# A change to a kernel

A Trainium2 kernel in raw Bass. Each change is traced through the code before it is run; then its result is given, and at the end why.

## The reference

~~~python
import numpy as np
import jax
import jax.numpy as jnp
def _softmax(x, axis=-1):
    return jax.nn.softmax(x, axis=axis)
def _gelu(x):
    return jax.nn.gelu(x, approximate=True)
def _silu(x):
    return jax.nn.silu(x)
def _sigmoid(x):
    return jax.nn.sigmoid(x)
def _layernorm(x, axis=-1, eps=1e-05):
    m = jnp.mean(x, axis=axis, keepdims=True)
    v = jnp.var(x, axis=axis, keepdims=True)
    return (x - m) / jnp.sqrt(v + eps)
def _scatter_add(tgt, idx, src, axis=0):
    return tgt.at[idx].add(src)
def _segment_sum(src, seg, n):
    return jax.ops.segment_sum(src, seg, n)
kernel_name = 'mk_gnn_resnorm_d2_gnn_r8_15daa0'
def setup_inputs(seed: int=0):
    np.random.seed(seed)
    _w = jnp.asarray
    def _rec_inputs():
        import jax
        import jax.numpy as jnp
        _gk = jax.random.key(seed)
        x = -0.0002117 + 1 * jax.random.normal(jax.random.fold_in(_gk, 1), (12500, 256), jnp.float32)
        src = jax.random.randint(jax.random.fold_in(_gk, 2), (200000,), 0, 12500, jnp.int32)
        dst = jax.random.randint(jax.random.fold_in(_gk, 3), (200000,), 0, 12500, jnp.int32)
        _o = jnp.argsort(dst, stable=True)
        src = src[_o]
        dst = dst[_o]
        edge_weight = jax.random.uniform(jax.random.fold_in(_gk, 12), (200000,), jnp.float32, 0.0, 0.999998)
        return (x, src, dst, edge_weight)
    x, src, dst, edge_weight = _rec_inputs()
    def _L0_gnn_setup():
        import jax, jax.numpy as jnp
        import numpy as np
        N, D_DIM, K, R = (12500, 256, 4, 16)
        E_RAND = 200000
        ETA, LAM, C = (0.5, 0.1, 0.5)
        key = jax.random.key(seed)
        k1, k2, k3, k4 = jax.random.split(key, 4)
        Z = jax.random.normal(k1, (N, D_DIM), jnp.float32)
        U = jax.random.normal(k2, (K, D_DIM, R), jnp.float32) / np.float32(np.sqrt(D_DIM))
        Dmat = jax.random.normal(k3, (D_DIM, D_DIM), jnp.float32) / np.float32(np.sqrt(D_DIM))
        head_w = jnp.ones((K,), jnp.float32) / K
        rnd = jax.random.randint(k4, (2, E_RAND), 0, N)
        loops = jnp.stack([jnp.arange(N), jnp.arange(N)])
        edge_index = jnp.concatenate([rnd, loops], axis=1)
        return {'Z': Z, 'U': U, 'Dmat': Dmat, 'head_w': head_w, 'edge_index': edge_index}
    _L0_gnn_all = _L0_gnn_setup()
    _L0_gnn_in = {k: v for k, v in _L0_gnn_all.items() if k in ('U', 'Dmat', 'head_w')}
    del _L0_gnn_all
    def _L1_gnn_setup():
        import jax, jax.numpy as jnp
        import numpy as np
        N = 12500
        E = 37500
        D = 256
        def _mean_aggregate(x, edge_index, num_nodes):
            src, dst = (edge_index[0], edge_index[1])
            msgs = x[src]
            summed = jax.ops.segment_sum(msgs, dst, num_segments=num_nodes)
            counts = jax.ops.segment_sum(jnp.ones((edge_index.shape[1],), x.dtype), dst, num_segments=num_nodes)
            return summed / jnp.maximum(counts, 1.0)[:, None]
        key = jax.random.key(seed)
        k1, k2, k3, k4, k5, k6 = jax.random.split(key, 6)
        x = jax.random.normal(k1, (N, D), dtype=jnp.float32)
        edge_index = jax.random.randint(k2, (2, E), 0, N, dtype=jnp.int64)
        edge_weight = jax.random.uniform(k3, (E,), dtype=jnp.float32)
        lim = 1.0 / np.sqrt(D)
        W_l = jax.random.uniform(k4, (D, D), dtype=jnp.float32, minval=-lim, maxval=lim)
        b_l = jax.random.uniform(k5, (D,), dtype=jnp.float32, minval=-lim, maxval=lim)
        W_r = jax.random.uniform(k6, (D, D), dtype=jnp.float32, minval=-lim, maxval=lim)
        return {'x': x, 'edge_index': edge_index, 'edge_weight': edge_weight, 'W_l': W_l, 'b_l': b_l, 'W_r': W_r}
    _L1_gnn_all = _L1_gnn_setup()
    _L1_gnn_in = {k: v for k, v in _L1_gnn_all.items() if k in ('W_l', 'b_l', 'W_r')}
    del _L1_gnn_all
    return {'x': x, 'src': src, 'dst': dst, 'edge_weight': edge_weight, 'L0_gnn_U': _L0_gnn_in['U'], 'L0_gnn_Dmat': _L0_gnn_in['Dmat'], 'L0_gnn_head_w': _L0_gnn_in['head_w'], 'L1_gnn_W_l': _L1_gnn_in['W_l'], 'L1_gnn_b_l': _L1_gnn_in['b_l'], 'L1_gnn_W_r': _L1_gnn_in['W_r']}
def reference(x, src, dst, edge_weight, L0_gnn_U, L0_gnn_Dmat, L0_gnn_head_w, L1_gnn_W_l, L1_gnn_b_l, L1_gnn_W_r):
    import jax
    import jax.numpy as jnp
    def _L0_gnn_ref(Z, U, Dmat, head_w, edge_index):
        import jax, jax.numpy as jnp
        import numpy as np
        N, D_DIM, K, R = (12500, 256, 4, 16)
        E_RAND = 200000
        ETA, LAM, C = (0.5, 0.1, 0.5)
        src, dst = (edge_index[0], edge_index[1])
        scale = np.float32(np.sqrt(R))
        ZU = jnp.einsum('nd,kdr->knr', Z, U)
        zs = ZU[:, src, :]
        zd = ZU[:, dst, :]
        logits = (zs * zd).sum(-1) / scale
        seg_max = jax.vmap(lambda l: jax.ops.segment_max(l, dst, num_segments=N))(logits)
        exp_l = jnp.exp(logits - seg_max[:, dst])
        seg_sum = jax.vmap(lambda e: jax.ops.segment_sum(e, dst, num_segments=N))(exp_l)
        alpha = exp_l / (seg_sum[:, dst] + 1e-16)
        weighted = alpha[..., None] * zs
        agg = jax.vmap(lambda w_: jax.ops.segment_sum(w_, dst, num_segments=N))(weighted)
        w = jax.nn.softmax(head_w)
        ssa = jnp.einsum('k,knr,kdr->nd', w, agg, U)
        Z_half = (1.0 - C) * Z + C * ssa
        DZ = Z_half @ Dmat.T
        residual = Z_half - DZ @ Dmat
        grad_step = Z_half + ETA * (residual @ Dmat)
        return jax.nn.relu(grad_step - ETA * LAM)
    def _L1_gnn_ref(x, edge_index, edge_weight, W_l, b_l, W_r):
        import jax, jax.numpy as jnp
        import numpy as np
        N = 12500
        E = 37500
        D = 256
        def _mean_aggregate(x, edge_index, num_nodes):
            src, dst = (edge_index[0], edge_index[1])
            msgs = x[src]
            summed = jax.ops.segment_sum(msgs, dst, num_segments=num_nodes)
            counts = jax.ops.segment_sum(jnp.ones((edge_index.shape[1],), x.dtype), dst, num_segments=num_nodes)
            return summed / jnp.maximum(counts, 1.0)[:, None]
        h = x
        agg = _mean_aggregate(x, edge_index, x.shape[0])
        out = agg @ W_l.T + b_l
        out = out + x @ W_r.T
        out = jax.nn.relu(out)
        return out + h
    edge_index = jnp.stack([src, dst])
    x = _layernorm(x + _L0_gnn_ref(x, L0_gnn_U, L0_gnn_Dmat, L0_gnn_head_w, edge_index), axis=-1)
    x = _layernorm(x + _L1_gnn_ref(x, edge_index, edge_weight, L1_gnn_W_l, L1_gnn_b_l, L1_gnn_W_r), axis=-1)
    return x
_drawn_inputs = setup_inputs
def setup_inputs(seed=0):
    import zlib
    import numpy as np
    out = dict(_drawn_inputs(seed))
    spreads = {'L0_gnn_head_w': (0.25, 0.6)}
    factors = {'L0_gnn_U': 3.195, 'L1_gnn_b_l': 4.6}
    for name, (base, spread) in spreads.items():
        noise = np.random.default_rng([zlib.crc32(name.encode()), seed]).standard_normal(out[name].shape)
        drawn = base * np.exp(spread * noise) if base else spread * noise
        out[name] = jnp.asarray(drawn.astype(out[name].dtype))
    for name, factor in factors.items():
        out[name] = (out[name] * factor).astype(out[name].dtype)
    return out
~~~

## The kernel

This version passes the check below. Parts that the changes do not touch are left out, as marked.

~~~python
from contextlib import ExitStack
import concourse.bass as bass
from concourse import mybir
P = 128
ALU = mybir.AluOpType
ACT = mybir.ActivationFunctionType
AX_X = mybir.AxisListType.X
F32 = mybir.dt.float32
I32 = mybir.dt.int32
U32 = mybir.dt.uint32
ETA, LAM = 0.5, 0.1
STEP = ETA * LAM
# ... lines 13 to 18 stand in the diff
def rounds(engine, n, body):
    body(0)
    with engine.Fori(1, n) as i:
        body(i)
def gnn_kernel(nc, x, src, dst, U, Dmat, head_w, W_l, b_l, W_r, out):
    N, D = x.shape
    E, = src.shape
    H, _, R = U.shape
    F = H * R
    KD = D // P
    NB = -(-N // P)
    GB = 7
    NG = NB // GB
    GN = GB * P
    NQ = -(-GB // 2)
    PAIRS = [range(2 * q, min(2 * q + 2, GB)) for q in range(NQ)]
    NP = NB * P
    TAIL = N - (NB - 1) * P
    C = 34
    NCH = 46
    COLS = C * NCH
    EP = COLS * P
    ELAST = E - COLS * (P - 1)
# ... lines 42 to 56 stand in the diff
    own = [nc.dram_tensor(f"own{k}", (NP, D), F32, kind="Internal").ap() for k in range(2)]
    with ExitStack() as ctx:
        def sb(name, shape, dt=F32):
            return ctx.enter_context(nc.sbuf_tensor("sb_" + name, shape, dt))
        def bank(name, n=1):
            return ctx.enter_context(nc.psum_tensor("ps_" + name, [P, n * 512], F32))
        def sem(name):
            return ctx.enter_context(nc.semaphore(name))
        def sems(name, n):
            return [sem(f"{name}{i}") for i in range(n)]
# ... lines 67 to 69 left out
        def in_big(words):
            at[0] += words
            assert at[0] <= S1 * C * D
# ... lines 73 to 83 stand in the diff
        same, ends = (rows0_words[:, k * COLS:(k + 1) * COLS] for k in (1, 2))
        Wraw = in_big(2 * KD * D).rearrange("p (w k n) -> p w k n", w=2, k=KD)
        Dm = in_big(KD * D).rearrange("p (k n) -> p k n", k=KD)
        DtD = in_big(KD * D).rearrange("p (k n) -> p k n", k=KD)
# ... lines 88 to 99 left out
        found = hn[:, 0:NB * FW].bitcast(I32).rearrange("p (b j) -> p b j", j=FW)
        ng0 = [n.rearrange("p b f -> p (b f)")[:, 0:GB * ROW].rearrange("p (b f) -> p b f", f=ROW) for n in ng1]
        tileT = [sb(f"tileT{s}", [P, 4 * P]) for s in range(2)]
        src_i = sb("src_i", [P, COLS + LOOK], I32)
        keep = sb("keep", [P, COLS])
        scratch = sb("scratch", [P, 1536])
        ident = sb("ident", [P, P])
        shift = sb("shift", [P, P])
        wrap = sb("wrap", [P, P])
# ... lines 109 to 112 left out
        node = sb("node", [P, NB])
        part_i = sb("part_i", [P, 1], I32)
        part = sb("part", [P, 1])
        Uc = sb("Uc", [P, KD, F])
        M = sb("M", [P, KD, D])
        G = sb("G", [F, D])
        WT = sb("WT", [P, 2, KD, D])
# ... lines 120 to 131 stand in the diff
        degree = sb("degree", [P, NB])
        filled = sb("filled", [P, NB])
        inv = sb("inv", [P, NB])
        tmpn = sb("tmpn", [P, NB])
        last_i = sb("last_i", [P, NB + 2 * GB], I32)
        scat_i = sb("scat_i", [P, NB], I32)
# ... lines 138 to 158 left out
        T = [T0[:, :], E0[:, :]]
        O = [O0[:, :], V0[:, 0:512]]
        B = [V0[:, 512:1024], V0[:, 1024:1536]]
        Q = [V0[:, 1536:2048], V0[:, 2048:2560]]
        zd_full = V0[:, 0:C * F].rearrange("p (c f) -> p c f", f=F)
        at_small = C * F
        kp_ps = V0[:, at_small:at_small + C]
        kneg = V0[:, at_small + C:at_small + 2 * C]
        zcar = V0[:, at_small + 2 * C:at_small + 2 * C + F]
        zhead = V0[:, at_small + 2 * C + F:at_small + 2 * C + 2 * F]
        assert at_small + 2 * C + 2 * F <= 5 * 512
# ... lines 170 to 187 stand in the diff
        idx_ready = sems("idx_ready", 2); zs_gathered = sems("zs_gathered", 2)
        zd_loaded = sems("zd_loaded", 2); zd_used = sems("zd_used", 2)
        zd_filled = sem("zd_filled"); zcar_saved = sem("zcar_saved"); product_done = sem("product_done")
        kneg_done = sem("kneg_done"); kp_copied = sem("kp_copied"); mcar_done = sem("mcar_done"); max_done = sem("max_done")
        diff_done = sem("diff_done"); exp_done = sem("exp_done"); exp_sb_done = sem("exp_sb_done"); weights_read = sem("weights_read"); max_stored = sem("max_stored")
        restart_added = sem("restart_added"); weighted = sem("weighted")
        sums_done = sems("sums_done", 2); scar_saved = sem("scar_saved"); rows0_stored = sems("rows0_stored", 2)
        mend_pe = sem("mend_pe"); mend_dve = sem("mend_dve"); mend_act = sem("mend_act"); mend_dma = sem("mend_dma")
        zd_begun = sem("zd_begun"); head_made = sem("head_made"); sums_begun = sem("sums_begun")
        bg_loaded = sems("bg_loaded", 2); bg_turned = sems("bg_turned", 2); bg_copied = sems("bg_copied", 2)
        bg_made = sems("bg_made", 2); bg_out = sems("bg_out", 2); bg_done = sems("bg_done", 2)
        bg_stored = sems("bg_stored", 2)
        def slot_sems(name):
            return [sems(f"{name}{layer}_", 2) for layer in range(2)]
        n_gathered = slot_sems("n_gathered"); n_loaded = slot_sems("n_loaded"); n_stored = slot_sems("n_stored")
        agg_step = sem("agg_step"); n_idx = sems("n_idx", 2); n_scaled = sem("n_scaled"); n_turned = sems("n_turned", 2)
        n_copied = sems("n_copied", 2); n_made = sems("n_made", 2); n_taken = sems("n_taken", 2)
        n_summed = sems("n_summed", 2); n_stats = sems("n_stats", 2); n_mv = sems("n_mv", 2)
        n_std = sems("n_std", 2); n_inv = sems("n_inv", 2); n_rstd = sems("n_rstd", 2); n_normed = sems("n_normed", 2)
        idx1_ready = sems("idx1_ready", S1); r_gathered = [sems(f"r_gathered{k}_", S1) for k in range(2)]
# ... lines 208 to 214 stand in the diff
            return dram.rearrange("(p c) f -> p c f", p=P)[:, bass.ds(c * C, C), :]
        def blocks(dram, g, first_block, n):
            return dram[bass.ds((g * GB + first_block) * P, n * P), :].rearrange("(b p) f -> p b f", p=P)
        def node_group(dram, g):
# ... lines 219 to 256 stand in the diff
                             ).then_inc(done, 16)
            def load_x(i, s, rows=P):
                wait(sp, xg_used[s], i)
                load_group(xg[s], x, 2 * i + s, xg_loaded[s], rows)
            def store_zu(i, s):
                sp.wait_ge(zu_copied, 2 * i + s + 1)
                sp.dma_start(node_group(zu_rows, 2 * i + s), zu[:, bass.ds((2 * i + s) * GB, GB), :]
# ... lines 264 to 269 stand in the diff
                for s in range(2):
                    store_zu(i - 1, s)
# ... lines 272 to 276 left out
            def bg_load(layer, g, rows=P):
                wait(sp, bg_done[layer], g)
# ... lines 279 to 282 left out
            sp.wait_ge(z_scattered, 16 * NB)
            sp.wait_ge(zcar_loaded, 16)
# ... lines 285 to 291 stand in the diff
                load_zd(i)
                bg_store(0, i - 1)
# ... lines 294 to 343 left out
        def _(pool):
            pool.iota(node_i[:, :], pattern=[[P, NB]], base=0, channel_multiplier=1).then_inc(iotas_done, 1)
            pool.iota(part_i[:, :], pattern=[[0, 1]], base=0, channel_multiplier=COLS).then_inc(iotas_done, 1)
            pool.iota(scratch[:, 512:512 + GN].bitcast(I32), pattern=[[1, GN]], base=0, channel_multiplier=0
# ... lines 348 to 355 stand in the diff
            for m, base, step in ((ident, 0, -1), (shift, -1, -1)):
                pool.affine_select(out=m[:, :], in_=m[:, :], compare_op=ALU.not_equal, fill=1.0, base=base,
                                   pattern=[[step, P]], channel_multiplier=1).then_inc(consts_done, 1)
            pool.affine_select(out=wrap[:, :], in_=wrap[:, :], compare_op=ALU.not_equal, fill=1.0, base=P - 1,
                               pattern=[[-1, P]], channel_multiplier=P).then_inc(consts_done, 1)
            def gather(to, table, index, done, limit=None):
                more = {} if limit is None else dict(bounds_check=limit, oob_is_err=False)
# ... lines 363 to 372 stand in the diff
                pool.sem_inc(gate, 1)
                for j in range(C):
                    gather(zs[s][:, j, :], zu_rows, idx[s][:, j:j + 1], zs_gathered[s])
# ... lines 376 to 387 stand in the diff
                for s in range(2):
                    gather_zs(i, s)
            for s in range(2):
                pool.wait_ge(rows0_stored[s], 16 * (NCH // 2))
# ... lines 392 to 421 left out
            for s in range(S1):
                pool.wait_ge(r_stored[s], 32 * (NCH // S1 + (s < NCH % S1)))
# ... lines 424 to 426 left out
            pool.indirect_dma_start(rows1, bass.IndirectOffsetOnAxis(ap=end_i[:, 0:1].bitcast(U32), axis=0),
                                    got[:, :], None, bounds_check=EP - 1, oob_is_err=False
                                    ).then_inc(mend_dma, 16)
            pool.wait_ge(mend_dma, 64)
            node_gathers(1)
# ... lines 432 to 449 stand in the diff
                            pe.wait_ge(xg_loaded[s], 32 * (i + 1))
                        for j, b in enumerate(PAIRS[q]):
                            for k in range(KD):
                                mm = pe.transpose(T[n % 2][:, j * D + k * P:j * D + (k + 1) * P],
                                                  xg[s][:, b, k * P:(k + 1) * P], ident[:, :])
                        mm.then_inc(xt_made, 1)
                    if n > 0:
                        m, s, q = n - 1, (n - 1) // NQ, (n - 1) % NQ
                        if m == 0:
                            wait(pe, zu_copied, 2 * i)
                        pe.wait_ge(xt_copied, 2 * NQ * i + m + 1)
                        for j, b in enumerate(PAIRS[q]):
                            for k in range(KD):
                                mm = pe.matmul(B[s][:, b * F:(b + 1) * F],
                                               tileT[m % 2][:, j * D + k * P:j * D + (k + 1) * P], Uc[:, k, :],
# ... lines 465 to 473 stand in the diff
            pe.wait_ge(w_dve, 1)
            for m in range(KD):
                for k in range(KD):
                    mm = pe.matmul(O[1][:, m * D:(m + 1) * D], DtD[:, k, m * P:(m + 1) * P], Dm[:, k, :],
                                   start=(k == 0), stop=(k == KD - 1))
            mm.then_inc(w_pe, 1)
            for w in range(2):
                if w == 1:
                    pe.wait_ge(w_dve, 2)
                for k in range(KD):
                    for m in range(KD):
                        mm = pe.transpose(O[0][:, k * D + m * P:k * D + (m + 1) * P],
                                          Wraw[:, w, m, k * P:(k + 1) * P], ident[:, :])
                mm.then_inc(w_pe, 1)
            pe.wait_ge(w_dve, 6)
# ... lines 489 to 497 stand in the diff
                def body(g):
                    pe.wait_ge(bg_loaded[layer], 32 * (g + 1))
                    for b in range(GB + 1):
                        if b < GB:
                            wait(pe, bg_copied[layer], GB * g + max(b + 1 - depth, 0))
                            for k in range(KD):
                                mm = pe.transpose(T[b % depth][:, k * P:(k + 1) * P], xg[0][:, b, k * P:(k + 1) * P],
                                                  ident[:, :])
                            mm.then_inc(bg_turned[layer], 1)
# ... lines 507 to 565 left out
            mm = pe.transpose(T[0][:, KD * P:(KD + 1) * P], scratch[:, 512 + KD * P:512 + (KD + 1) * P], ident[:, :])
            mm.then_inc(mend_pe, 1)
            pe.wait_ge(mend_dve, DA + 7)
            for k in range(KD):
                mm = pe.transpose(T[1][:, k * P:(k + 1) * P], scratch[:, 1024 + k * (P + 1):1024 + k * (P + 1) + P],
                                  ident[:, :])
            mm.then_inc(mend_pe, 1)
# ... lines 573 to 590 stand in the diff
                    act.sem_inc(xg_used[s], 1)
                    act.wait_ge(zu_made, 2 * i + s + 1)
# ... lines 593 to 609 stand in the diff
                    if b < GB:
                        act.wait_ge(bg_turned[layer], GB * g + b + 1)
                        act.copy(tileT[b % 2][:, 0:KD * P], T[b % depth][:, 0:KD * P]).then_inc(bg_copied[layer], 1)
                    if b == 0:
                        wait(act, bg_stored[layer], 16 * g)
# ... lines 615 to 701 left out
        def _(dve):
            steps = [0]
            def done(ins, which=dve_step):
# ... lines 705 to 772 stand in the diff
            done(dve.scalar_tensor_tensor(out=ends, in0=same, scalar=OUT_OF_RANGE, in1=ends, op0=ALU.mult,
                                          op1=ALU.add))
            dve.tensor_reduce(keep_all[:, :], keep[:, :], AX_X, ALU.min)
            done(dve.tensor_reduce(endf[:, 0:1], ends, AX_X, ALU.min))
            done(dve.tensor_scalar(endf[:, 1:2], keep[:, 0:1], -1.0, -OUT_OF_RANGE, ALU.add, ALU.mult))
# ... lines 778 to 783 stand in the diff
            for w in range(2):
# ... lines 785 to 790 left out
            dve.wait_ge(consts_done, 6)
# ... lines 792 to 811 left out
            dve.tensor_scalar(G[0:F, :], O[1][0:F, 0:D], hws[:, 3:4], None, ALU.mult).then_inc(w_dve, 1)
            for to, times in ((M, 1.0), (WT[:, 1], 2.0)):
                for k in range(KD):
# ... lines 815 to 837 stand in the diff
            done(dve.tensor_copy(zcar, zcar0[:, :]))
            def edge_chunks(i):
                for s in range(2):
                    c = 2 * i + s
                    kp = keep[:, bass.ds(c * C, C)]
                    kp0 = keep[:, bass.ds(c * C, 1)]
# ... lines 844 to 855 stand in the diff
                    dve.wait_ge(zd_filled, c + 1)
                    dve.tensor_copy(zcar, zd_full[:, C - 1, :]).then_inc(zcar_saved, 1)
                    dve.wait_ge(zs_gathered[s], 16 * C * (i + 1))
                    dve.tensor_tensor(zd[s], zd_full, zs[s], ALU.mult).then_inc(product_done, 1)
# ... lines 860 to 1117 left out
~~~

## The check

Each version is built for the chip and then run in the instruction-level simulator with its race detector on. The run must end, and the outputs must be finite and agree with the reference within bounds. A version can fail by a data race, a semaphore race, a deadlock, NaN or inf, wrong values, a read of memory that it has not written, or a refusal by the build. The simulator fills memory that was never written with NaN and refuses most reads of bytes that still belong to an earlier tile.

## Change 1, to the kernel above

~~~diff
--- before.py
+++ after.py
@@ -13,6 +13,7 @@
 MIX = 0.5
 LOWEST = -1.0e38
 OUT_OF_RANGE = float(1 << 20)
+BF16 = mybir.dt.bfloat16
 def wait(engine, semaphore, count):
     if not isinstance(count, int) or count > 0:
         engine.wait_ge(semaphore, count)
@@ -42,15 +43,15 @@
     ROW = F + 2 * H
     FW = 64
     NF = E // FW
-    NK = -(-NF // FW)
-    FTAIL = NF - (NK - 1) * FW
+    FP = 125
+    FQ = NF // FP
     S1 = 3
     CA = 22
     LOOK = S1 * C
-    assert NG * GB == NB and NG % 2 == 0 and NCH % 2 == 0 and NG < NCH // S1 and 0 < ELAST <= COLS and NF * FW == E
+    assert FP * FQ == NF and FQ * FW <= C * F and NG * GB == NB and NG % 2 == 0 and NCH % 2 == 0 and NG < NCH // S1 and 0 < ELAST <= COLS and NF * FW == E
     assert E <= EP and D == 2 * P
     zu_rows = nc.dram_tensor("zu_rows", (NP, F), F32, kind="Internal").ap()
-    z_at_start = nc.dram_tensor("z_at_start", (EP, F), F32, kind="Internal").ap()
+    z_at_start = nc.dram_tensor("z_at_start", (EP + NP, F), F32, kind="Internal").ap()
     rows0 = nc.dram_tensor("rows0", (EP, ROW), F32, kind="Internal").ap()
     x1 = nc.dram_tensor("x1", (NP, D), F32, kind="Internal").ap()
     rows1 = nc.dram_tensor("rows1", (EP, D), F32, kind="Internal").ap()
@@ -73,11 +74,13 @@
             return big[:, at[0] - words:at[0]]
         regA = in_big(4 * C * F)
         dst_i = regA[:, 2 * C * F:2 * C * F + COLS + 2].bitcast(I32)
-        zero = sb("zero", [P, C * F // 4])
+        zero = sb("zero", [P, 1])
         zs = [regA[:, s * C * F:(s + 1) * C * F].rearrange("p (c f) -> p c f", f=F) for s in range(2)]
         zd = [regA[:, (2 + s) * C * F:(3 + s) * C * F].rearrange("p (c f) -> p c f", f=F) for s in range(2)]
         zu = in_big(NB * F).rearrange("p (b f) -> p b f", f=F)
-        onehot = [in_big(GN)[0:NK, :] for _ in range(2)]
+        fence = regA[0:FP, 3 * C * F:3 * C * F + FQ * FW].bitcast(I32).rearrange("p (c j) -> p c j", j=FW)
+        hot_lo = in_big(FQ * P // 2)[0:FP, :].bitcast(BF16).rearrange("p (c j) -> p c j", j=P)
+        hot_hi = in_big(FQ * NB // 2)[0:FP, :].bitcast(BF16).rearrange("p (c j) -> p c j", j=NB)
         rows0_words = in_big(2 * C * ROW)
         row0 = [rows0_words[:, s * C * ROW:(s + 1) * C * ROW].rearrange("p (c f) -> p c f", f=ROW) for s in range(2)]
         col_i = rows0_words[:, 0:COLS].bitcast(I32)
@@ -120,12 +123,12 @@
         bias = sb("bias", [1, D])
         hw = sb("hw", [F, 3, H])
         hws = sb("hws", [F, 4])
-        fence_i = sb("fence_i", [NK, FW + 2], I32)
-        fence = sb("fence", [NK, FW + 1])
-        lo = sb("lo", [NK, NG])
-        hi = sb("hi", [NK, NG])
+        digit = sb("digit", [FP, 2, FQ], I32)
+        below = sb("below", [P, P])
+        ones = sb("ones", [P, P])
+        hist = sb("hist", [P, NB])
+        hist_before = sb("hist_before", [P, NB])
         fcount = sb("fcount", [P, NB])
-        fbase = sb("fbase", [P, NB])
         frow = sb("frow", [P, NB])
         frow_i = sb("frow_i", [P, NB], I32)
         first = sb("first", [P, NB + 1])
@@ -170,18 +173,15 @@
         ex = E0[:, 0:2 * H * C].rearrange("p (a h c) -> p a h c", a=2, h=H)
         T_of = [t.rearrange("p (j f) -> p j f", f=D) for t in T + Q]
         O_of = [t.rearrange("p (j f) -> p j f", f=D) for t in O + B]
-        pads_set = sem("pads_set"); zero_set = sem("zero_set")
+        pads_set = sem("pads_set")
         fences_loaded = sem("fences_loaded"); edges_loaded = sem("edges_loaded")
-        weights_loaded = sem("weights_loaded"); iotas_done = sem("iotas_done"); consts_done = sem("consts_done")
-        zero_filled = sems("zero_filled", 2)
-        ZERO_EARLY = NG + 3
-        pads_fence = sem("pads_fence")
+        weights_loaded = sem("weights_loaded"); u_loaded = sem("u_loaded"); iotas_done = sem("iotas_done"); consts_done = sem("consts_done")
         xg_loaded = sems("xg_loaded", 2); xg_used = sems("xg_used", 2)
         xt_made = sem("xt_made"); xt_copied = sem("xt_copied"); zu_made = sem("zu_made"); zu_copied = sem("zu_copied")
         zu_stored = sem("zu_stored"); dve_step = sem("dve_step")
-        hot_made = sems("hot_made", 2); hot_used = sems("hot_used", 2); picked_used = sems("picked_used", 2)
-        hot_begun = sem("hot_begun"); compared = sem("compared"); counted = sem("counted")
-        row_step = sem("row_step"); rows_known = sem("rows_known"); found_rows = sem("found_rows")
+        hot_made = sem("hot_made"); hist_made = sem("hist_made"); hist_scanned = sem("hist_scanned")
+        rows_counted = sem("rows_counted"); row_step = sem("row_step"); rows_known = sem("rows_known")
+        found_rows = sems("found_rows", 2); zd_zeroed = sem("zd_zeroed")
         first_known = sem("first_known"); next_made = sem("next_made"); nodes_known = sem("nodes_known"); z_scattered = sem("z_scattered")
         zcar_loaded = sem("zcar_loaded")
         w_pe = sem("w_pe"); w_dve = sem("w_dve"); w_exp = sem("w_exp")
@@ -208,7 +208,7 @@
         keepc_made = sem("keepc_made"); col_summed = sem("col_summed")
         r_stored = sems("r_stored", S1); car1_saved = sem("car1_saved")
         DA = 15
-        NW = 9
+        NW = 5
         gate = sem("gate")
         block = ctx.enter_context(nc.Block())
         def edge_cols(dram, c):
@@ -219,38 +219,33 @@
             return blocks(dram, g, 0, GB)
         @block.sync
         def _(sp):
-            sp.wait_ge(pads_fence, 2)
-            every = dst[0:E:FW]
-            with nc.allow_non_contiguous_dma(reason="one word of every 64"):
-                sp.dma_start(fence_i[0:NK - 1, 0:FW], every[0:(NK - 1) * FW].rearrange("(k j) -> k j", j=FW)
+            for a, b in ((0, 112), (112, FP)):
+                sp.dma_start(fence[a:b], dst[a * FQ * FW:b * FQ * FW].rearrange("(p c j) -> p c j", c=FQ, j=FW)
                              ).then_inc(fences_loaded, 16)
-                sp.dma_start(fence_i[NK - 1:NK, 0:FTAIL], every[(NK - 1) * FW:NF].rearrange("(k j) -> k j", k=1)
-                             ).then_inc(fences_loaded, 16)
-                sp.dma_start(fence_i[0:NK - 1, FW + 1:FW + 2],
-                             dst[FW * FW:FW * FW * (NK - 1) + 1:FW * FW].rearrange("(k j) -> k j", j=1)
-                             ).then_inc(fences_loaded, 16)
+            def load_weights():
+                sp.dma_start(Dm[:, :, :], Dmat.rearrange("(k p) n -> p k n", p=P)).then_inc(weights_loaded, 16)
+                sp.dma_start(Wraw[:, 0, :, :], W_l.rearrange("(k p) n -> p k n", p=P)).then_inc(weights_loaded, 16)
+                sp.dma_start(Wraw[:, 1, :, :], W_r.rearrange("(k p) n -> p k n", p=P)).then_inc(weights_loaded, 16)
+                sp.dma_start(bias[:, :], b_l.rearrange("(a n) -> a n", a=1)).then_inc(weights_loaded, 16)
+                sp.dma_start(hw[:, 0, :], head_w.rearrange("(a n) -> a n", a=1).broadcast_to([F, H])
+                           ).then_inc(weights_loaded, 16)
+            EVEN = 112
+            def load_edges():
+                whole_d = dst[0:COLS * (P - 1)].rearrange("(p c) -> p c", c=COLS)
+                whole_s = src[0:COLS * (P - 1)].rearrange("(p c) -> p c", c=COLS)
                 sp.wait_ge(pads_set, 3)
-                whole = dst[0:COLS * (P - 1)].rearrange("(p c) -> p c", c=COLS)
-                sp.dma_start(dst_i[0:P - 1, 1:COLS + 1], whole).then_inc(edges_loaded, 16)
+                for a, b in ((0, EVEN), (EVEN, P - 1)):
+                    sp.dma_start(dst_i[a:b, 1:COLS + 1], whole_d[a:b]).then_inc(edges_loaded, 16)
+                    sp.dma_start(src_i[a:b, 0:COLS], whole_s[a:b]).then_inc(edges_loaded, 16)
                 sp.dma_start(dst_i[P - 1:P, 1:ELAST + 1],
                              dst[COLS * (P - 1):E].rearrange("(p c) -> p c", p=1)).then_inc(edges_loaded, 16)
-                sp.dma_start(dst_i[1:P, 0:1], whole[:, COLS - 1:COLS]).then_inc(edges_loaded, 16)
-                sp.dma_start(dst_i[0:P - 1, COLS + 1:COLS + 2],
-                             dst[COLS:COLS * (P - 1) + 1:COLS].rearrange("(p c) -> p c", c=1)
-                             ).then_inc(edges_loaded, 16)
-            sp.dma_start(src_i[0:P - 1, 0:COLS], src[0:COLS * (P - 1)].rearrange("(p c) -> p c", c=COLS)
-                         ).then_inc(edges_loaded, 16)
-            sp.dma_start(src_i[P - 1:P, 0:ELAST],
-                         src[COLS * (P - 1):E].rearrange("(p c) -> p c", p=1)).then_inc(edges_loaded, 16)
-            for h in range(H):
-                sp.dma_start(Uc[:, :, h * R:(h + 1) * R], U[h].rearrange("(k p) r -> p k r", p=P)
-                             ).then_inc(weights_loaded, 16)
-            sp.dma_start(Dm[:, :, :], Dmat.rearrange("(k p) n -> p k n", p=P)).then_inc(weights_loaded, 16)
-            sp.dma_start(Wraw[:, 0, :, :], W_l.rearrange("(k p) n -> p k n", p=P)).then_inc(weights_loaded, 16)
-            sp.dma_start(Wraw[:, 1, :, :], W_r.rearrange("(k p) n -> p k n", p=P)).then_inc(weights_loaded, 16)
-            sp.dma_start(bias[:, :], b_l.rearrange("(a n) -> a n", a=1)).then_inc(weights_loaded, 16)
-            sp.dma_start(hw[:, 0, :], head_w.rearrange("(a n) -> a n", a=1).broadcast_to([F, H])
-                         ).then_inc(weights_loaded, 16)
+                sp.dma_start(src_i[P - 1:P, 0:ELAST],
+                             src[COLS * (P - 1):E].rearrange("(p c) -> p c", p=1)).then_inc(edges_loaded, 16)
+                with nc.allow_non_contiguous_dma(reason="a word of each partition"):
+                    sp.dma_start(dst_i[1:P, 0:1], whole_d[:, COLS - 1:COLS]).then_inc(edges_loaded, 16)
+                    sp.dma_start(dst_i[0:P - 1, COLS + 1:COLS + 2],
+                                 dst[COLS:COLS * (P - 1) + 1:COLS].rearrange("(p c) -> p c", c=1)
+                                 ).then_inc(edges_loaded, 16)
             def load_group(to, dram, g, done, rows=P):
                 sp.dma_start(to[:, 0:GB - 1, :], blocks(dram, g, 0, GB - 1)).then_inc(done, 16)
                 sp.dma_start(to[0:rows, GB - 1, :], dram[bass.ds((g * GB + GB - 1) * P, rows), :]
@@ -264,6 +259,8 @@
                              ).then_inc(zu_stored, 16)
             load_x(0, 0)
             load_x(0, 1)
+            load_edges()
+            load_weights()
             with sp.Fori(1, NG // 2 - 1) as i:
                 for s in range(2):
                     load_x(i, s)
@@ -285,7 +282,7 @@
             def load_zd(i):
                 for s in range(2):
                     wait(sp, zd_used[s], i)
-                    sp.dma_start(zd[s], edge_cols(z_at_start, 2 * i + s)).then_inc(zd_loaded[s], 16)
+                    sp.dma_start(zd[s], edge_cols(z_at_start[0:EP, :], 2 * i + s)).then_inc(zd_loaded[s], 16)
             load_zd(0)
             bg_load(0, 0)
             with sp.Fori(1, NG - 1) as i:
@@ -348,8 +345,6 @@
                       ).then_inc(iotas_done, 1)
             pool.iota(col_i, pattern=[[1, COLS]], base=0, channel_multiplier=0
                       ).then_inc(iotas_done, 1)
-            pool.iota(fence_i[:, FW:FW + 1], pattern=[[0, 1]], base=0, channel_multiplier=FW
-                      ).then_inc(iotas_done, 1)
             for m in (ident, shift, wrap):
                 pool.memset(m[:, :], 0.0).then_inc(consts_done, 1)
             pool.wait_ge(consts_done, 3)
@@ -363,10 +358,9 @@
                 pool.indirect_dma_start(to, None, table, bass.IndirectOffsetOnAxis(ap=index.bitcast(U32), axis=0),
                                         **more).then_inc(done, 16)
             dst_rows = dst.rearrange("(r j) -> r j", j=FW)
-            for g in range(NG):
-                pool.wait_ge(rows_known, g + 1)
-                for b in range(g * GB, (g + 1) * GB):
-                    gather(found[:, b, :], dst_rows, frow_i[:, b:b + 1], found_rows)
+            pool.wait_ge(rows_known, 1)
+            for b in range(NB):
+                gather(found[:, b, :], dst_rows, frow_i[:, b:b + 1], found_rows[b // (NB // 2)])
             def gather_zs(i, s):
                 pool.wait_ge(idx_ready[s], i + 1)
                 wait(pool, sums_done[s], i)
@@ -376,12 +370,9 @@
             pool.wait_ge(zu_stored, 16 * NG)
             gather_zs(0, 0)
             pool.wait_ge(nodes_known, 1)
-            for q in range(2):
-                pool.wait_ge(zero_filled[q], 16 * (NCH // 2))
             for b in range(NB):
                 pool.indirect_dma_start(z_at_start, bass.IndirectOffsetOnAxis(ap=scat_i[:, b:b + 1].bitcast(U32), axis=0),
-                                        zu[:, b, :], None, bounds_check=EP - 1, oob_is_err=False
-                                        ).then_inc(z_scattered, 16)
+                                        zu[:, b, :], None).then_inc(z_scattered, 16)
             gather(zcar0[:, :], zu_rows, dst_i[:, 1:2], zcar_loaded)
             gather_zs(0, 1)
             with pool.Fori(1, NCH // 2) as i:
@@ -432,18 +423,25 @@
         @block.tensor
         def _(pe):
             pe.wait_ge(consts_done, 6)
-            def pick(i):
-                for s in range(2):
-                    pe.wait_ge(hot_made[s], i + 1)
-                    wait(pe, picked_used[s], i)
-                    for b in range(GB):
-                        mm = pe.matmul(Q[s][:, b * (FW + 1):(b + 1) * (FW + 1)], onehot[s][:, b * P:(b + 1) * P],
-                                       fence[:, :], start=True, stop=True)
-                    mm.then_inc(hot_used[s], 1)
+            def place_fences():
+                pe.wait_ge(hot_made, 2)
+                for c in range(FQ):
+                    mm = pe.matmul(Q[0][:, 0:NB], hot_lo[:, c, :], hot_hi[:, c, :], start=(c == 0), stop=(c == FQ - 1))
+                mm.then_inc(hist_made, 1)
+            def count_fences():
+                pe.wait_ge(hist_scanned, 2)
+                pe.matmul(Q[1][:, 0:NB], below[:, :], hist[:, :], start=True, stop=False)
+                pe.matmul(Q[1][:, 0:NB], ones[:, :], hist_before[:, :], start=False, stop=True
+                          ).then_inc(rows_counted, 1)
             def project(i):
                 if isinstance(i, int):
-                    pe.wait_ge(weights_loaded, 16 * NW)
+                    pe.wait_ge(u_loaded, 16 * H)
                 for n in range(2 * NQ + 1):
+                    if isinstance(i, int):
+                        if n == NQ:
+                            place_fences()
+                        elif n == NQ + 2:
+                            count_fences()
                     if n < 2 * NQ:
                         s, q = n // NQ, n % NQ
                         if q == 0:
@@ -465,9 +463,14 @@
                                                start=(k == 0), stop=(k == KD - 1))
                         if q == NQ - 1:
                             mm.then_inc(zu_made, 1)
-            rounds(pe, NG // 2, lambda i: (pick(i), project(i)))
+            rounds(pe, NG // 2, project)
+            pe.wait_ge(first_known, 1)
+            pe.matmul(Q[0][:, 0:NB], shift[:, :], first[:, 0:NB], start=True, stop=False)
+            pe.matmul(Q[0][:, 0:NB], wrap[:, :], first[:, 1:NB + 1], start=False, stop=True).then_inc(next_made, 1)
             for m in range(KD):
                 for k in range(KD):
+                    if m == 0 and k == 0:
+                        pe.wait_ge(weights_loaded, 16 * NW)
                     mm = pe.matmul(O[0][:, m * D:(m + 1) * D], Dm[:, k, m * P:(m + 1) * P], Dm[:, k, :],
                                    start=(k == 0), stop=(k == KD - 1))
             mm.then_inc(w_pe, 1)
@@ -489,9 +492,6 @@
             for k in range(KD):
                 mm = pe.matmul(O[1][0:F, 0:D], Uc[:, k, :], M[:, k, :], start=(k == 0), stop=(k == KD - 1))
             mm.then_inc(w_pe, 1)
-            pe.wait_ge(first_known, 1)
-            pe.matmul(Q[0][:, 0:NB], shift[:, :], first[:, 0:NB], start=True, stop=False)
-            pe.matmul(Q[0][:, 0:NB], wrap[:, :], first[:, 1:NB + 1], start=False, stop=True).then_inc(next_made, 1)
             def background(layer):
                 right_of = M if layer == 0 else WT[:, 1]
                 depth = 1 if layer == 0 else 2
@@ -573,18 +573,12 @@
             dense(1)
         @block.scalar
         def _(act):
-            z_flat = z_at_start.rearrange("(p a) f -> p (a f)", p=P)
-            def fill(k, q):
-                wait(act, zero_filled[q], 16 * k)
-                k = 2 * k + q
-                act.dma_start(z_flat[:, bass.ds(k * C * F, C * F)].rearrange("p (a c) -> p a c", a=4),
-                              zero[:, :].unsqueeze(1).broadcast_to([P, 4, C * F // 4])).then_inc(zero_filled[q], 16)
-            act.wait_ge(zero_set, 1)
+            for h in range(H):
+                act.dma_start(Uc[:, :, h * R:(h + 1) * R], U[h].rearrange("(k p) r -> p k r", p=P)
+                              ).then_inc(u_loaded, 16)
             def project(i):
                 for s in range(2):
                     for q in range(NQ):
-                        if q % 2 == 0:
-                            fill(2 * i + s, q // 2)
                         n, width = s * NQ + q, len(PAIRS[q]) * D
                         act.wait_ge(xt_made, 2 * NQ * i + n + 1)
                         act.copy(tileT[n % 2][:, 0:width], T[n % 2][:, 0:width]).then_inc(xt_copied, 1)
@@ -593,17 +587,11 @@
                     act.copy(zu[:, bass.ds((2 * i + s) * GB, GB), :],
                              B[s][:, 0:GB * F].rearrange("p (b f) -> p b f", f=F)).then_inc(zu_copied, 1)
             rounds(act, NG // 2, project)
-            act.wait_ge(edges_loaded, 16 * 6)
+            act.wait_ge(edges_loaded, 16 * 8)
             for s in range(2):
                 act.copy(idx[s][:, :], src_i[:, s * C:(s + 1) * C]).then_inc(idx_ready[s], 1)
-            with act.Fori(NG, ZERO_EARLY) as k:
-                for q in range(2):
-                    fill(k, q)
             act.wait_ge(w_dve, 8)
             act.activation(hw[:, 1, :], hw[:, 0, :], ACT.Exp, bias=hws[:, 0:1]).then_inc(w_exp, 1)
-            with act.Fori(ZERO_EARLY, NCH // 2) as k:
-                for q in range(2):
-                    fill(k, q)
             def background(layer, g):
                 depth = 1 if layer == 0 else 2
                 for b in range(GB + 1):
@@ -705,68 +693,38 @@
                 steps[0] += 1
                 ins.then_inc(dve_step, 1)
                 dve.wait_ge(dve_step, steps[0])
-            dve.memset(fence_i[:, 0:FW], 1 << 20).then_inc(pads_fence, 1)
-            dve.memset(fence_i[:, FW + 1:FW + 2], 1 << 20).then_inc(pads_fence, 1)
             dve.memset(dst_i[:, 1:COLS + 2], N).then_inc(pads_set, 1)
             dve.memset(dst_i[:, 0:1], -1).then_inc(pads_set, 1)
             dve.memset(src_i[:, :], 0).then_inc(pads_set, 1)
-            dve.memset(zero[:, :], 0.0).then_inc(zero_set, 1)
             dve.memset(last_i[:, NB:NB + 2 * GB], 0)
             dve.memset(neg_step[:, :], -ETA * LAM)
             dve.memset(eps[:, :], 1e-5)
             dve.memset(ones_row[:, :], 1.0)
             dve.memset(first[:, NB:NB + 1], float(E))
-            dve.wait_ge(iotas_done, 5)
+            dve.memset(ones[:, :], 1.0)
+            dve.memset(hist_before[:, 0:1], 0.0)
+            dve.memset(zero[:, :], 0.0)
+            dve.wait_ge(iotas_done, 4)
             dve.tensor_copy(node[:, :], node_i[:, :])
             dve.tensor_copy(part[:, :], part_i[:, :])
             count = scratch[:, 512:512 + GN].bitcast(I32)
-            dve.wait_ge(fences_loaded, 48)
-            dve.tensor_copy(fence[:, :], fence_i[:, 0:FW + 1])
-            done(dve.tensor_copy(hi[:, 0:1], fence_i[:, FW + 1:FW + 2]))
-            done(dve.tensor_copy(lo[:, 0:1], fence[:, 0:1]))
-            done(dve.memset(lo[0:1, 0:1], -1.0))
-            for g in range(1, NG):
-                dve.tensor_scalar(lo[:, g:g + 1], lo[:, 0:1], float(-g * GN), None, ALU.add)
-                ins = dve.tensor_scalar(hi[:, g:g + 1], hi[:, 0:1], float(-g * GN), None, ALU.add)
-            done(ins)
-            def make_hot(i, s):
-                g = 2 * i + s
-                wait(dve, hot_used[s], i)
-                dve.tensor_scalar(onehot[s], count[0:NK, :], hi[:, bass.ds(g, 1)], None, ALU.is_gt
-                                  ).then_inc(hot_begun, 1)
-                dve.wait_ge(hot_begun, g + 1)
-                dve.scalar_tensor_tensor(out=onehot[s], in0=count[0:NK, :], scalar=lo[:, bass.ds(g, 1)],
-                                         in1=onehot[s], op0=ALU.is_gt, op1=ALU.subtract).then_inc(hot_made[s], 1)
-            def count_fences(i, s):
-                g = 2 * i + s
-                dve.wait_ge(hot_used[s], i + 1)
-                q = Q[s][:, 0:GB * (FW + 1)].rearrange("p (b j) -> p b j", j=FW + 1)
-                less = scratch[:, 0:GB * FW].rearrange("p (b j) -> p b j", j=FW)
-                who = node[:, bass.ds(g * GB, GB)].unsqueeze(2).broadcast_to([P, GB, FW])
-                wait(dve, counted, g)
-                dve.tensor_tensor(less, q[:, :, 0:FW], who, ALU.is_lt).then_inc(compared, 1)
-                dve.tensor_copy(fbase[:, bass.ds(g * GB, GB)], q[:, :, FW]).then_inc(picked_used[s], 1)
-                dve.wait_ge(compared, g + 1)
-                own_blocks = bass.ds(g * GB, GB)
-                dve.tensor_reduce(fcount[:, own_blocks], less, AX_X, ALU.add).then_inc(counted, 1)
-                dve.wait_ge(counted, g + 1)
-                dve.wait_ge(picked_used[s], i + 1)
-                dve.scalar_tensor_tensor(out=frow[:, own_blocks], in0=fcount[:, own_blocks], scalar=-1.0,
-                                         in1=fbase[:, own_blocks], op0=ALU.add, op1=ALU.add).then_inc(row_step, 1)
-                dve.wait_ge(row_step, 2 * g + 1)
-                dve.tensor_scalar(frow[:, own_blocks], frow[:, own_blocks], 0.0, None, ALU.max).then_inc(row_step, 1)
-                dve.wait_ge(row_step, 2 * g + 2)
-                dve.tensor_copy(frow_i[:, own_blocks], frow[:, own_blocks]).then_inc(rows_known, 1)
-            make_hot(0, 0)
-            make_hot(0, 1)
-            count_fences(0, 0)
-            with dve.Fori(1, NG // 2) as i:
-                make_hot(i, 0)
-                count_fences(i - 1, 1)
-                make_hot(i, 1)
-                count_fences(i, 0)
-            count_fences(NG // 2 - 1, 1)
-            dve.wait_ge(edges_loaded, 16 * 6)
+            dve.wait_ge(fences_loaded, 32)
+            dve.tensor_scalar(digit[:, 0, :], fence[:, :, 0], P - 1, None, ALU.bitwise_and)
+            done(dve.tensor_scalar(digit[:, 1, :], fence[:, :, 0], P.bit_length() - 1, None, ALU.logical_shift_right))
+            for k, hot, wide in ((0, hot_lo, P), (1, hot_hi, NB)):
+                dve.tensor_tensor(hot, count[0:FP, 0:wide].unsqueeze(1).broadcast_to([FP, FQ, wide]),
+                                  digit[:, k, :].unsqueeze(2).broadcast_to([FP, FQ, wide]), ALU.is_equal
+                                  ).then_inc(hot_made, 1)
+            done(dve.tensor_scalar(below[:, :], count[:, 0:P], node[:, 0:1], None, ALU.is_gt))
+            dve.wait_ge(hist_made, 1)
+            dve.tensor_copy(hist[:, :], Q[0][:, 0:NB]).then_inc(hist_scanned, 1)
+            dve.tensor_tensor_scan(hist_before[:, 1:NB], ones[:, 0:NB - 1], Q[0][:, 0:NB - 1], 0.0, ALU.mult, ALU.add
+                                   ).then_inc(hist_scanned, 1)
+            dve.wait_ge(rows_counted, 1)
+            dve.tensor_scalar(frow[:, :], Q[1][:, 0:NB], -1.0, 0.0, ALU.add, ALU.max).then_inc(row_step, 1)
+            dve.wait_ge(row_step, 1)
+            dve.tensor_copy(frow_i[:, :], frow[:, :]).then_inc(rows_known, 1)
+            dve.wait_ge(edges_loaded, 16 * 8)
             dve.tensor_tensor(keep[:, :], dst_i[:, 1:COLS + 1], dst_i[:, 0:COLS], ALU.is_equal)
             dve.tensor_copy(ends, col_i)
             done(dve.tensor_tensor(same, dst_i[:, 1:COLS + 1], dst_i[:, 2:COLS + 2], ALU.is_equal))
@@ -778,6 +736,27 @@
             done(dve.scalar_tensor_tensor(out=endf[:, 2:3], in0=endf[:, 0:1], scalar=part[:, 0:1], in1=endf[:, 1:2],
                                           op0=ALU.add, op1=ALU.add))
             done(dve.tensor_copy(end_i[:, :], endf[:, 2:3]))
+            for g in range(NG):
+                if g % (NG // 2) == 0:
+                    dve.wait_ge(found_rows[g // (NG // 2)], 16 * (NB // 2))
+                less = scratch[:, 0:GB * FW].rearrange("p (b j) -> p b j", j=FW)
+                who = node[:, g * GB:(g + 1) * GB].unsqueeze(2).broadcast_to([P, GB, FW])
+                done(dve.tensor_tensor(less, found[:, g * GB:(g + 1) * GB, :], who, ALU.is_lt))
+                done(dve.tensor_reduce(fcount[:, g * GB:(g + 1) * GB], less, AX_X, ALU.add))
+            dve.scalar_tensor_tensor(out=first[:, 0:NB], in0=frow[:, :], scalar=float(FW), in1=fcount[:, :],
+                                     op0=ALU.mult, op1=ALU.add).then_inc(first_known, 1)
+            dve.wait_ge(next_made, 1)
+            done(dve.tensor_tensor(degree[:, :], Q[0][:, 0:NB], first[:, 0:NB], ALU.subtract))
+            dve.tensor_scalar(filled[:, :], degree[:, :], 0.0, None, ALU.is_gt)
+            dve.tensor_scalar(last_i[:, 0:NB], Q[0][:, 0:NB], -1.0, 0.0, ALU.add, ALU.max)
+            done(dve.tensor_scalar(inv[:, :], degree[:, :], 1.0, None, ALU.max))
+            dve.scalar_tensor_tensor(out=tmpn[:, :], in0=node[:, :], scalar=float(EP), in1=first[:, 0:NB],
+                                     op0=ALU.add, op1=ALU.subtract)
+            dve.tensor_scalar(hist[:, :], filled[:, :], -1.0, -1.0, ALU.add, ALU.mult)
+            done(dve.reciprocal(inv[:, :], inv[:, :]))
+            done(dve.tensor_tensor(tmpn[:, :], tmpn[:, :], hist[:, :], ALU.mult))
+            dve.tensor_tensor(inv[:, :], inv[:, :], filled[:, :], ALU.mult)
+            dve.tensor_tensor(scat_i[:, :], first[:, 0:NB], tmpn[:, :], ALU.add).then_inc(nodes_known, 1)
             dve.wait_ge(weights_loaded, 16 * NW)
             dve.wait_ge(w_pe, 1)
             dve.tensor_copy(DtD[:, :, :].rearrange("p k n -> p (k n)"), O[0][:, :]).then_inc(w_dve, 1)
@@ -815,23 +794,6 @@
                     dve.scalar_tensor_tensor(out=to[:, k, k * P:(k + 1) * P], in0=ident[:, :], scalar=times,
                                              in1=to[:, k, k * P:(k + 1) * P], op0=ALU.mult, op1=ALU.add
                                              ).then_inc(w_dve, 1)
-            dve.wait_ge(found_rows, 16 * NB)
-            for g in range(NG):
-                less = scratch[:, 0:GB * FW].rearrange("p (b j) -> p b j", j=FW)
-                who = node[:, g * GB:(g + 1) * GB].unsqueeze(2).broadcast_to([P, GB, FW])
-                done(dve.tensor_tensor(less, found[:, g * GB:(g + 1) * GB, :], who, ALU.is_lt))
-                done(dve.tensor_reduce(fcount[:, g * GB:(g + 1) * GB], less, AX_X, ALU.add))
-            dve.scalar_tensor_tensor(out=first[:, 0:NB], in0=frow[:, :], scalar=float(FW), in1=fcount[:, :],
-                                     op0=ALU.mult, op1=ALU.add).then_inc(first_known, 1)
-            dve.wait_ge(next_made, 1)
-            done(dve.tensor_tensor(degree[:, :], Q[0][:, 0:NB], first[:, 0:NB], ALU.subtract))
-            dve.tensor_scalar(filled[:, :], degree[:, :], 0.0, None, ALU.is_gt)
-            dve.tensor_scalar(last_i[:, 0:NB], Q[0][:, 0:NB], -1.0, 0.0, ALU.add, ALU.max)
-            done(dve.tensor_scalar(inv[:, :], degree[:, :], 1.0, None, ALU.max))
-            dve.tensor_scalar(tmpn[:, :], filled[:, :], -1.0, -OUT_OF_RANGE, ALU.add, ALU.mult)
-            done(dve.reciprocal(inv[:, :], inv[:, :]))
-            dve.tensor_tensor(inv[:, :], inv[:, :], filled[:, :], ALU.mult)
-            dve.tensor_tensor(scat_i[:, :], first[:, 0:NB], tmpn[:, :], ALU.add).then_inc(nodes_known, 1)
             dve.memset(scar[:, :], 0.0)
             done(dve.memset(mx[1][:, :, C:C + 1], LOWEST))
             dve.wait_ge(zcar_loaded, 16)
@@ -844,12 +806,15 @@
                     dve.wait_ge(zd_loaded[s], 16 * (i + 1))
                     wait(dve, zcar_saved, c)
                     dve.tensor_copy(kp_ps, kp).then_inc(kp_copied, 1)
+                    dve.wait_ge(kp_copied, c + 1)
+                    dve.copy_predicated(zd[s], kp_ps.bitcast(U32).unsqueeze(2).broadcast_to([P, C, F]),
+                                        zero[:, 0:1].unsqueeze(2).broadcast_to([P, C, F])).then_inc(zd_zeroed, 1)
+                    dve.wait_ge(zd_zeroed, c + 1)
                     dve.scalar_tensor_tensor(out=zd[s][:, 0, :], in0=zcar, scalar=kp0, in1=zd[s][:, 0, :],
                                              op0=ALU.mult, op1=ALU.add).then_inc(zd_begun, 1)
                     dve.tensor_scalar(kneg, kp, -1.0, -LOWEST, ALU.add, ALU.mult).then_inc(kneg_done, 1)
                     dve.tensor_copy(mx[s][:, :, 0:1], mx[1 - s][:, :, C:C + 1]).then_inc(mcar_done, 1)
                     dve.wait_ge(zd_begun, c + 1)
-                    dve.wait_ge(kp_copied, c + 1)
                     for f in range(F):
                         ins = dve.tensor_tensor_scan(zd_full[:, :, f], kp_ps, zd[s][:, :, f], 0.0, ALU.mult, ALU.add)
                     ins.then_inc(zd_filled, 1)
~~~

### Trace

1. The diff in order.
   - `BF16` is added. `FP, FQ` replace `NK, FTAIL`. `z_at_start` grows to EP+NP rows.
   - `zero` shrinks to [P,1]. `fence` becomes a view of `regA`. `hot_lo` and `hot_hi` replace `onehot`.
   - `digit`, `below`, `ones`, `hist` and `hist_before` are new. `fbase`, `lo` and `hi` go.
   - `zero_filled`, `zero_set`, `pads_fence` and the pick semaphores go. `u_loaded`, `hot_made`, `hist_made`, `hist_scanned`, `rows_counted`, `zd_zeroed` and a pair of `found_rows` arrive. NW becomes 5.
   - SP: fences in two DMAs, `load_edges` and `load_weights` moved, `load_zd` slices `[0:EP]`.
   - Pool: one iota removed, one `rows_known` wait, scatter without bounds and without the zero-fill wait.
   - PE: `place_fences` and `count_fences` in Q[0], Q[1]; the next-node matmuls move earlier.
   - ACT: the U loads replace every `fill`.
   - DVE: histogram code, node code moved earlier, `scat_i` formula changed, `copy_predicated` per chunk.

2. Constants: NB=98, NG=14, NP=12544, COLS=1564, EP=200192, ELAST=1372, NF=3125=125·25, FQ·FW=1600≤2176. The printed `in_big` parts total 8704+6272+1600+1225+4896+1024+512+512=24745 words of 26112, 1033 more than before. Any further `in_big` calls in lines 88-99 are left out, so the total cannot be formed. 1225 words hold 2450 bf16 values = 25·98, so the view divides.

3. Does `fence` overlap live data? It covers `regA` words 6528 to 8127, inside zd[1]. `dst_i` covers 4352 to 5917, inside zd[0]. zd[1] is loaded only after `sp.wait_ge(z_scattered, 16 * NB)`, which follows `nodes_known`, hence the digit reads. Disjoint in time and space.

4. Histogram arithmetic. `fence[:, :, 0]` is dst[64k], and 125·1600=200000=E, so every fence word is loaded; two DMAs give 32. The digits are v&127 and v>>7. The 25 matmuls give hist[p,b], the number of fences at node 128b+p. `below` is p>p' as lhsT, and the scan makes hist_before[:,b] the sum over earlier blocks. Their sum is the count of smaller fences, as before. The scan has one PSUM input only, as the PSUM page of the Trainium skill demands. Q[0] and Q[1] are separate banks; the second writer of Q[0] comes after `hist_scanned` 2.

5. Could the new waits form a cycle? PE at n=4 of project(0) needs `hot_made` 2, which needs only fences and iotas. The remaining printed iotas are four, matching `iotas_done, 4`. At n=6 PE needs `hist_scanned` 2, which needs `hist_made`, already issued. `u_loaded` reaches 64 from ACT's first four DMAs. DVE's `next_made` needs PE past its rounds, which need ACT and SP only. No cycle appears.

6. Counts: `edges_loaded` gets 4+2+2=8 DMAs, both waiters ask 16·8. `weights_loaded` gets 5. `found_rows` receive 49 gathers each; DVE waits at g=0 and g=7, 7·7=49 blocks. All agree.

7. Node code. `filled` is finished when `done(inv max)` returns, `hist` is reused after `rows_counted`, and `tmpn` is multiplied after the reciprocal's `done`. A filled node gets scat=first; an empty one gets first+(node+EP−first)=EP+node, at most 212735, inside EP+NP rows. All indices are distinct and in bounds, so dropping the bounds check costs nothing.

8. With the fill removed, who writes rows 0..EP−1 of `z_at_start` before `load_zd`? Only rows that begin a filled node's run. All other rows hold NaN and are loaded into zd. `copy_predicated` then puts zero where keep is 1.0. The mask is a PSUM U32 view of `kp_ps`, waited by `kp_copied`; data and output are SBUF. The question is whether every row with keep 0 is written.

9. Real runs: keep 0 at edge e means dst changes, node dst[e] is filled and its first is e, so the row is written. At partition starts, `dst_i[:, 0:1]` is the previous edge (−1 for partition 0). These rows close.

10. Padding: partition 127 has `dst_i` = N=12500 from the memset in columns past ELAST. Edge row E=200000 is partition 127, column 1372. Its predecessor has dst at most 12499, so `is_equal` gives keep 0. Node 12500 is block 97, partition 84: frow=3124, fcount=64, first=200000; node 12501 has the same first, so degree 0 and filled 0. Its scatter goes to row EP+12500, not row E. Row E of `z_at_start` is never written.

11. Consequence: column 1372 is in chunk 40 (40·34=1360), offset 12. There the mask is 0 and NaN stays in zd[0][127,12,:]. The scan computes 0·state+NaN=NaN. Offsets 13 onward have keep 1 and zero added, so 1·NaN stays NaN; `zcar` copies it and chunks 41 to 45 carry it. `dve.tensor_tensor(zd[s], zd_full, zs[s], ALU.mult)` makes NaN products on the way to the exponential. The old fill put zeros there.

12. Does NaN reach an output? It runs forward within partition 127, and node gathers read rows below E. The cross-partition mending and its transposes are partly left out, so whether partition 127's carry taints others cannot be closed. NaN on the way is certain if unwritten DRAM reads back as NaN.

13. Remaining places: SP's pads wait precedes the edge loads; `z_scattered` orders the scatter before the loads. The race candidates close there.

14. Weighing: semaphores, counts and indices hold. The riskiest access is the load of unwritten `z_at_start` rows; the mask cleans all but padding row E, which has keep 0 and no writer. A refusal of the load itself would be G, but predication lets most NaN be discarded. The forecast is NaN on the way, with a fair chance that it stays in discarded padding and the version passes.

Verdict before the run: it produces NaN or inf (chance of passing: 42 in 100).

### Result

The version produced NaN or inf.

~~~text
NonfiniteError: z_at_start has 260416 nan elements, 93.49724264705883%
~~~

## Trying a fix

Step 8 found it: 93.497% makes 260416 NaN elements 4069 of the 4352 rows in one `load_zd` chunk. `copy_predicated` follows the refused read. Only a writer before the scatter cures it, row E included, so the fill of rows below `EP` must return.

~~~diff
--- before.py
+++ after.py
@@ -75,5 +75,5 @@
         regA = in_big(4 * C * F)
         dst_i = regA[:, 2 * C * F:2 * C * F + COLS + 2].bitcast(I32)
-        zero = sb("zero", [P, 1])
+        zero = sb("zero", [P, C * F // 8])
         zs = [regA[:, s * C * F:(s + 1) * C * F].rearrange("p (c f) -> p c f", f=F) for s in range(2)]
         zd = [regA[:, (2 + s) * C * F:(3 + s) * C * F].rearrange("p (c f) -> p c f", f=F) for s in range(2)]
@@ -174,5 +174,6 @@
         T_of = [t.rearrange("p (j f) -> p j f", f=D) for t in T + Q]
         O_of = [t.rearrange("p (j f) -> p j f", f=D) for t in O + B]
-        pads_set = sem("pads_set")
+        pads_set = sem("pads_set"); zero_set = sem("zero_set")
+        zero_filled = sems("zero_filled", 2)
         fences_loaded = sem("fences_loaded"); edges_loaded = sem("edges_loaded")
         weights_loaded = sem("weights_loaded"); u_loaded = sem("u_loaded"); iotas_done = sem("iotas_done"); consts_done = sem("consts_done")
@@ -371,4 +372,6 @@
             gather_zs(0, 0)
             pool.wait_ge(nodes_known, 1)
+            for q in range(2):
+                pool.wait_ge(zero_filled[q], 16 * (NCH // 2))
             for b in range(NB):
                 pool.indirect_dma_start(z_at_start, bass.IndirectOffsetOnAxis(ap=scat_i[:, b:b + 1].bitcast(U32), axis=0),
@@ -577,7 +580,16 @@
                 act.dma_start(Uc[:, :, h * R:(h + 1) * R], U[h].rearrange("(k p) r -> p k r", p=P)
                               ).then_inc(u_loaded, 16)
+            z_flat = z_at_start[0:EP, :].rearrange("(p a) f -> p (a f)", p=P)
+            def fill(k, q):
+                wait(act, zero_filled[q], 16 * k)
+                k = 2 * k + q
+                act.dma_start(z_flat[:, bass.ds(k * C * F, C * F)].rearrange("p (a c) -> p a c", a=8),
+                              zero[:, :].unsqueeze(1).broadcast_to([P, 8, C * F // 8])).then_inc(zero_filled[q], 16)
+            act.wait_ge(zero_set, 1)
             def project(i):
                 for s in range(2):
                     for q in range(NQ):
+                        if q % 2 == 0:
+                            fill(2 * i + s, q // 2)
                         n, width = s * NQ + q, len(PAIRS[q]) * D
                         act.wait_ge(xt_made, 2 * NQ * i + n + 1)
@@ -591,4 +603,7 @@
             for s in range(2):
                 act.copy(idx[s][:, :], src_i[:, s * C:(s + 1) * C]).then_inc(idx_ready[s], 1)
+            with act.Fori(NG, NCH // 2) as k:
+                for q in range(2):
+                    fill(k, q)
             act.wait_ge(w_dve, 8)
             act.activation(hw[:, 1, :], hw[:, 0, :], ACT.Exp, bias=hws[:, 0:1]).then_inc(w_exp, 1)
@@ -704,5 +719,5 @@
             dve.memset(ones[:, :], 1.0)
             dve.memset(hist_before[:, 0:1], 0.0)
-            dve.memset(zero[:, :], 0.0)
+            dve.memset(zero[:, :], 0.0).then_inc(zero_set, 1)
             dve.wait_ge(iotas_done, 4)
             dve.tensor_copy(node[:, :], node_i[:, :])
~~~

The 46 fills write all 1564 rows of each partition's share, and Pool waits for 23 on each semaphore before scattering, so every loaded row is finite. The histogram, earlier node work and predication stay. `zero` takes 272 words, half its old size, which offsets the new tiles; three semaphores return. The main risk is a second fault in `copy_predicated` or later chunks, which the refused first load may have hidden. Chance of passing: 82 in 100.

The patched version passed the check.

The run confirms that writing the loaded rows first cures the fault; the patched version was not run on a chip. It gives up dropping the fill, and the scatter waits for it again. "Only a writer before the scatter cures it" and "must return" go too far: not loading unwritten rows would also do. `copy_predicated`, now writing zeros over zeros, could go with `zd_zeroed`.

## Why change 1 failed

The check refuses NaN in what a DMA reads, whatever a later instruction discards. The rule comes from the stated NaN fill and the message. Before change 1, `fill` wrote every row below EP, and Pool waited for all 46 fills before it scattered, so no load met an unwritten row.

On a chip (not run), the mask would discard stale words wherever keep is 1. Padding row E has keep 0 and no writer, so stale bytes would enter partition 127. Whether they spread rests on left-out lines, so harm is unclear.

The trace in hindsight. The forecast was right. The cause was only partly right: step 8 named the unwritten rows loaded into zd, but steps 11 and 14 put the failure at row E in chunk 40. Step 8's "The question is whether every row with keep 0 is written" was therefore too narrow: every row that is loaded must have been written. Step 14's "predication lets most NaN be discarded" is false as a defence: the count is taken on `z_at_start` itself. Its "A refusal of the load itself would be G" uses a label that is not defined here; the outcome was reported as NaN. Step 5's "which need ACT and SP only" is false: the first round also waits on `hot_made` and `hist_scanned` from DVE, earlier in its order, so no cycle follows. Step 12 rested on left-out lines. Row E recounts correctly (200000 − 127·1564 = 1372); the patched version's fill writes it.

To carry over. When a change drops the zero-fill of a DRAM buffer that is then scattered sparsely and loaded whole, check the load itself: a mask applied afterwards does not stop a checker that counts NaN in what is read. Also list the rows that the mask leaves without a writer.
